# A change to a kernel

A Trainium2 kernel in raw Bass. Each change is traced through the code before it is run; then its result is given, and at the end why.

## The inputs

From the reference program:

~~~python
kernel_name = 'mk_adaln_ffn_d1_seqx_r8_489a11'
~~~

The reference program's inputs, by name, type and shape:

~~~text
x: float32 [8, 128, 256]
cond_2048: float32 [8, 256]
L0_cond_ada_w: float32 [256, 1536]
L0_cond_ada_b: float32 [1536]
L0_cond_qkv_w: float32 [256, 6144]
L0_cond_qkv_b: float32 [6144]
L0_cond_out_w: float32 [2048, 256]
L0_cond_out_b: float32 [256]
L0_cond_ffn_w1: float32 [256, 1024]
L0_cond_ffn_b1: float32 [1024]
L0_cond_ffn_w2: float32 [1024, 256]
L0_cond_ffn_b2: float32 [256]
L0_ffn_W_fc: float32 [1024, 256]
L0_ffn_W_proj: float32 [256, 1024]
~~~

## The kernel

This version passes the check below. Parts that the changes do not touch are left out, as marked.

~~~python
from contextlib import ExitStack
import concourse.bass as bass
from concourse import mybir
F32 = mybir.dt.float32
F32R = mybir.dt.float32r
BF16 = mybir.dt.bfloat16
ALU = mybir.AluOpType
ACT = mybir.ActivationFunctionType
AX = mybir.AxisListType
P = 128
B = 8
D = 256
KD = D // P
H = 16
HG = 4
NG = H // HG
SQ = 4
NQ = B // SQ
TQ = SQ * P
HID = 1024
NC = HID // P
UG = NQ * HG
NU = NG * UG
# ... lines 24 to 30 left out
NA = 6 * KD
QB, KB, VB = NA, NA + H, NA + 2 * H
# ... lines 33 to 37 left out
def adaln_block(nc, x, cond, ada_w, ada_b, qkv_w, qkv_b, out_w, out_b, ffn_w1, ffn_b1, ffn_w2, ffn_b2,
                w_fc, w_proj, out):
    ctx = ExitStack()
    with ctx:
# ... lines 42 to 51 left out
        raw_qk = sb("raw_qk", [P, 2 * KD, HG * P])
        raw_v = sb("raw_v", [P, KD, HG * P])
        raw_o = sb("raw_o", [P, HG, D])
        raw_w2 = sb("raw_w2", [P, NC * D // 2])
        wqk_hi = sb("wqk_hi", [P, 2 * KD, HG * P], F32R)
        wqk_lo = sb("wqk_lo", [P, 2 * KD, HG * P], F32R)
        wv_hi = sb("wv_hi", [P, KD, HG * P], F32R)
        wv_lo = sb("wv_lo", [P, KD, HG * P], F32R)
        wo_hi = sb("wo_hi", [P, HG, D], F32R)
        wo_lo = sb("wo_lo", [P, HG, D], F32R)
        w1_hi = sb("w1_hi", [P, KD * HID], F32R)
        w1_lo = sb("w1_lo", [P, KD * HID], F32R)
        w2_hi = sb("w2_hi", [P, NC * D], F32R)
        w2_lo = sb("w2_lo", [P, NC * D], F32R)
        v_hi = sb("v_hi", [P, B, HG * P], F32R)
        v_lo = sb("v_lo", [P, B, HG * P], F32R)
        q_hi = sb("q_hi", [P, TQ], F32R)
        q_lo = sb("q_lo", [P, TQ], F32R)
# ... lines 70 to 73 left out
        o_hi = sb("o_hi", [P, TQ], F32R)
        o_lo = sb("o_lo", [P, TQ], F32R)
# ... lines 76 to 89 left out
        t_w = sb("t_w", [P, NG, 2 * PIECE], BF16)
# ... lines 91 to 95 left out
        neg_half = sb("neg_half", [P, SQ])
# ... lines 97 to 100 left out
        scratch = sb("scratch", [P, SQ])
        ones = sb("ones", [P, 2], F32R)
        ms = sb("ms", [P, B])
        rms = sb("rms", [P, B])
# ... lines 105 to 114 left out
        h2_hi, h2_lo = (q_hi, k_hi), (q_lo, k_lo)
        w1_chunks, wv_chunks, wo_chunks = (
            tuple(t.rearrange("p (c t) -> p c t", t=TQ) for t in (hi, lo)) for hi, lo in (
# ... lines 118 to 120 left out
        w1T = wqk_hi[:, :, :].rearrange("p a b -> p (a b)")
        w2T = wqk_lo[:, :, :].rearrange("p a b -> p (a b)")
        pv_left = hbuf[:, 0, :]
        bank = [ctx.enter_context(nc.psum_tensor(f"bank{n}", [P, TQ], F32)) for n in range(BO)]
        pv_pair = ctx.enter_context(nc.psum_tensor("pv_pair", [P, 2 * TQ], F32))
        bank += [pv_pair[:, 0:TQ], pv_pair[:, TQ:2 * TQ]]
        bank += [ctx.enter_context(nc.psum_tensor(f"bank{n}", [P, TQ], F32)) for n in range(BY, 8)]
        pv_main, pv_rest = (pv_pair[:, :].rearrange("p (s x t) -> p s x t", s=SQ, x=2)[:, :, n, :] for n in range(2))
# ... lines 129 to 133 left out
        zeroed, ident_set, half_set = sem("zeroed"), sem("ident_set"), sem("half_set")
# ... lines 135 to 138 left out
        mod_a, mod_d, xs_hi, xs_lo = sem("mod_a"), sem("mod_d"), sem("xs_hi"), sem("xs_lo")
# ... lines 140 to 142 left out
        q_mm, k_mm, s_mm, t_mm, v_mm, pv_mm, out_mm = (
            sem(n) for n in ("q_mm", "k_mm", "s_mm", "t_mm", "v_mm", "pv_mm", "out_mm"))
        q_h, k_h, exp_done, p_h, o_h, v_h = (sem(n) for n in ("q_h", "k_h", "exp_done", "p_h", "o_h", "v_h"))
        o_main = sem("o_main")
        max_done, nb_done, rinv_done, q_l, k_l, p_l, o_l, v_l, y_acc = (
            sem(n) for n in ("max_done", "nb_done", "rinv_done", "q_l", "k_l", "p_l", "o_l", "v_l", "y_acc"))
# ... lines 149 to 155 left out
        wt_mm, w1T_done, w2T_done = sem("wt_mm"), sem("w1T_done"), sem("w2T_done")
        relu_done = sem("relu_done")
        z_mm, r_done, r_h, r_l, sq_done, sq_sum, sum_h, sum_l, sum_mm, y3_mm, fin = (
            sem(n) for n in ("z_mm", "r_done", "r_h", "r_l", "sq_done", "sq_sum", "sum_h", "sum_l", "sum_mm", "y3_mm", "fin"))
        ones_set, ms_done, rms_done = sem("ones_set"), sem("ms_done"), sem("rms_done")
        block = ctx.enter_context(nc.Block())
        qkv_v = qkv_w.rearrange("(k p) (s g n) -> g s p k n", p=P, s=3, g=NG)
        out_v = out_w.rearrange("(g a p) d -> g p a d", g=NG, a=HG)
        w2_v = ffn_w2.rearrange("(n c p) d -> n p c d", n=2, p=P)
        fc_v = w_fc.rearrange("(g n p) d -> g p n d", g=NG, p=P)
        proj_v = w_proj.rearrange("(m p) (g c) -> g p m c", p=P, g=NG)
# ... lines 167 to 173 stand in the diff
        def group_units(G, js, last=False):
            for j in js:
                g, jj = (G, j) if j < UG else (G + 1, j - UG)
                vs = V_AT.get(jj, ())
                if last and jj in (5, 6):
                    vs = ()
                yield g, jj, vs, not (last and jj == UG - 1)
        def cols(quad, s=None):
            return slice(quad * TQ, (quad + 1) * TQ) if s is None else slice((quad * SQ + s) * P, (quad * SQ + s + 1) * P)
        def hidden(quad, c):
            if quad == 1:
                return v_hi[:, c, :], v_lo[:, c, :]
            if c < 4:
                return tuple(t[:, c, :] for t in w1_chunks)
            return tuple(t[:, c % 2, :] for t in (wv_chunks if c < 6 else wo_chunks))
        @block.sync
        def _(sp):
            sp.dma_start(xt[:, 0:SQ, :], x[0:SQ].rearrange("b t d -> t b d")).then_inc(x_in[0], 16)
            sp.dma_start(crow, cond).then_inc(cond_in, 16)
            sp.dma_start(arow, ada_b.rearrange("(n p) -> n p", p=P)).then_inc(arow_in, 16)
            sp.dma_start(ada_w1, ada_w[:, 0:2 * D].rearrange("(k p) n -> p k n", p=P)).then_inc(ada1_in, 16)
            sp.dma_start(xt[:, SQ:B, :], x[SQ:B].rearrange("b t d -> t b d")).then_inc(x_in[1], 16)
# ... lines 196 to 205 left out
            with sp.Fori(0, NG - 1) as G:
# ... lines 207 to 209 left out
                sp.wait_ge(wqk_l, HG * G + HG)
# ... lines 211 to 223 left out
            sp.wait_ge(wqk_l, HG * NG)
# ... lines 225 to 227 left out
            for b in range(B):
                sp.wait_ge(fin, b + 1)
# ... lines 230 to 232 left out
        def _(pool):
            nc.gpsimd.memset(ident[:, :], 0.0).then_inc(zeroed, 1)
            nc.gpsimd.memset(neg_half[:, :], -0.5).then_inc(half_set, 1)
# ... lines 236 to 238 left out
            def lo_part(lo, raw, hi, hi_sem, count, lo_sem):
                pool.wait_ge(hi_sem, count)
                nc.gpsimd.tensor_tensor(lo, raw, hi.bitcast(F32), ALU.subtract).then_inc(lo_sem, 1)
            def wv_lo_part(k, count):
                lo_part(wv_lo[:, k, :], raw_v[:, k, :], wv_hi[:, k, :], wv_h, count, wv_l)
            def wqk_lo_part(a, count):
                s = slice(a * P, (a + 1) * P)
                lo_part(wqk_lo[:, :, s], raw_qk[:, :, s], wqk_hi[:, :, s], wqk_h, count, wqk_l)
            def wo_lo_part(n, count):
                s = slice(2 * n, 2 * n + 2)
                lo_part(wo_lo[:, s, :], raw_o[:, s, :], wo_hi[:, s, :], wo_h, count, wo_l)
            def w1_lo_part(n):
                s = slice(n * TQ, (n + 1) * TQ)
                lo_part(w1_lo[:, s], raw_w1[:, s], w1_hi[:, s], w1_h, n + 1, w1_l)
            def w2_lo_part(n):
                s, r = slice(n * TQ, (n + 1) * TQ), slice(n % 2 * TQ, (n % 2 + 1) * TQ)
                lo_part(w2_lo[:, s], raw_w2[:, r], w2_hi[:, s], w2_h, n + 1, w2_l)
            def rstd_of(e):
                s = slice(e * SQ, (e + 1) * SQ)
                pool.wait_ge(mv_done, e + 1)
                nc.gpsimd.tensor_scalar(var_eps[:, s], mv[:, s, 1], LN_EPS, 1.0, ALU.add, ALU.mult).then_inc(ve_done, 1)
                if e == 0:
                    pool.wait_ge(half_set, 1)
                pool.wait_ge(ve_done, e + 1)
                nc.gpsimd.tensor_tensor(rstd[:, s], var_eps[:, s], neg_half[:, :], ALU.pow).then_inc(rstd_done, 1)
# ... lines 264 to 271 left out
            def ternary_values(G):
                pool.wait_ge(t_q, G + 1)
                dst = t_w[:, G, :] if isinstance(G, int) else t_w[:, bass.ds(G, 1), :].rearrange("p g n -> p (g n)")
# ... lines 275 to 277 left out
            def unit(G, j, last=False):
                normalise(UG * G + j, j)
                if j == 0:
                    wqk_lo_part(3, HG * G + 4)
# ... lines 282 to 285 left out
                if last:
# ... lines 287 to 289 left out
                    if j == UG - 2:
# ... lines 291 to 296 left out
                if j == 5:
                    wqk_lo_part(0, HG * G + HG + 1)
                    wqk_lo_part(1, HG * G + HG + 2)
                if j == 6:
                    wqk_lo_part(2, HG * G + HG + 3)
# ... lines 302 to 309 left out
                unit(0, j)
            with pool.Fori(0, NG - 1) as G:
                for g, j, _, _ in group_units(G, range(2, UG + 2)):
                    unit(g, j)
                    if j == 0:
                        ternary_signs(G)
                    if j == 1:
                        ternary_values(G)
            for j in range(2, UG):
                unit(NG - 1, j, last=True)
            ternary_signs(NG - 1)
            rstd_of(3)
            ternary_values(NG - 1)
            for quad in range(NQ):
                for c in range(1, NC):
                    pool.wait_ge(sq_done, NC * quad + c + 1)
                    if c > 1:
                        pool.wait_ge(sq_sum, (NC - 1) * quad + c - 1)
                    nc.gpsimd.tensor_tensor(h2_sum[:, quad, :], h2_sum[:, quad, :], h2[:, c % 2, :], ALU.add).then_inc(sq_sum, 1)
                pool.wait_ge(ms_done, quad + 1)
                nc.gpsimd.tensor_tensor(rms[:, quad * SQ:(quad + 1) * SQ], ms[:, quad * SQ:(quad + 1) * SQ], neg_half[:, :],
                                        ALU.pow).then_inc(rms_done, 1)
        @block.scalar
        def _(act):
            def hi_part(hi, raw, hi_sem):
                nc.scalar.activation(hi, raw, ACT.Copy).then_inc(hi_sem, 1)
            def wv_hi_part(k, loaded):
                act.wait_ge(wv_in, loaded)
                hi_part(wv_hi[:, k, :], raw_v[:, k, :], wv_h)
            def wqk_hi_part(a, loaded):
                act.wait_ge(wqk_in, loaded)
                hi_part(wqk_hi[:, :, a * P:(a + 1) * P], raw_qk[:, :, a * P:(a + 1) * P], wqk_h)
            def wo_hi_part(n, loaded):
                act.wait_ge(wo_in, loaded)
                hi_part(wo_hi[:, 2 * n:2 * n + 2, :], raw_o[:, 2 * n:2 * n + 2, :], wo_h)
            def modulate(e, shift, scale, src):
# ... lines 346 to 348 left out
                if e >= 1:
                    act.wait_ge(xs_lo, KD * e)
# ... lines 351 to 356 left out
                hi_part(x_hi[:, 0, cols(quad)], xfull[:, 0, :], xs_hi)
                act.wait_ge(mod_d, e + 1)
                hi_part(x_hi[:, 1, cols(quad)], xfull[:, 1, :], xs_hi)
            def biased_hi(hi, psum, at, ready, count, hi_sem):
                act.wait_ge(ready, count)
                act.nop(nofuse=True)
                nc.scalar.activation(hi, psum, ACT.Identity, bias=bias[:, bass.ds(at, 1)]).then_inc(hi_sem, 1)
            def v_hi_part(b, count, src=BV):
                act.wait_ge(v_mm, count)
                hi_part(v_hi[:, b, :], bank[src][:, :], v_h)
            def p_hi_part(i):
                act.wait_ge(t_mm, i + 1)
                hi_part(p_split[:, :, 0, :], bank[BV][:, :].rearrange("p (s t) -> p s t", s=SQ), p_h)
            def o_hi_part(G, j):
                biased_hi(o_hi[:, :].rearrange("p (s t) -> p s t", s=SQ), pv_main, HG * G + VB + j % HG, pv_mm, UG * G + j + 1, o_h)
            def before(G, j):
                return (G, j - 1) if j else (G - 1, UG - 1)
            def unit(G, j, vs, more, last=False):
                i = UG * G + j
                if not (isinstance(i, int) and i == 0):
                    p_hi_part(i - 1)
                act.wait_ge(nb_done, i + 1)
                for s in range(SQ):
                    e = nc.scalar.activation(prob[:, j % 2, s, :], bank[BS][:, s * P:(s + 1) * P], ACT.Exp,
                                             bias=nbias[:, j % 2, s:s + 1], scale=SCALE,
                                             accum_out=rowsum[:, j % 2, s:s + 1])
                e.then_inc(exp_done, 1)
                if more:
                    G1, j1 = (G, j + 1) if j < UG - 1 else (G + 1, 0)
                    biased_hi(q_hi[:, :], bank[BQ][:, :], HG * G1 + QB + j1 % HG, q_mm, i + 2, q_h)
                    biased_hi(k_hi[:, :], bank[BK][:, :], HG * G1 + KB + j1 % HG, k_mm, i + 2, k_h)
# ... lines 388 to 393 left out
                if not last:
# ... lines 395 to 404 left out
                else:
                    if j == 2:
                        act.wait_ge(tern_in, 32 * NG)
                        nc.scalar.activation(t_bf[:, :], t_raw[:, :, :].rearrange("p a b -> p (a b)"), ACT.Copy).then_inc(t_cast, 1)
                    if j in W2_AT:
                        n = W2_AT[j]
                        act.wait_ge(w2_in, 16 * (n // 2 + 1))
                        hi_part(w2_hi[:, n * TQ:(n + 1) * TQ], raw_w2[:, n % 2 * TQ:(n % 2 + 1) * TQ], w2_h)
                    for n in W1_AT.get(j, ()):
                        act.wait_ge(w1_in, 16)
                        s = slice(n * TQ, (n + 1) * TQ)
# ... lines 416 to 421 stand in the diff
                    v_hi_part(vs[1], v_count(G, j, 1), BQ)
            wqk_hi_part(0, 32)
            for k in range(KD):
                wv_hi_part(k, 16)
            modulate(0, SHIFT1, SCALE1, bank[0:2])
            wqk_hi_part(1, 32)
            modulate(1, SHIFT1, SCALE1, bank[6:8])
            act.wait_ge(small_cp, 3)
            biased_hi(q_hi[:, :], bank[BQ][:, :], QB, q_mm, 1, q_h)
            biased_hi(k_hi[:, :], bank[BK][:, :], KB, k_mm, 1, k_h)
            v_hi_part(0, 1)
            wqk_hi_part(2, 32)
            unit(0, 0, (), True)
            for b in range(1, SQ):
                v_hi_part(b, b + 1, V_FIRST[b])
            unit(0, 1, V_AT[1], True)
            with act.Fori(0, NG - 1) as G:
                for g, j, vs, more in group_units(G, range(2, UG + 2)):
# ... lines 440 to 448 stand in the diff
                    m = nc.scalar.activation(yT[:, c, cols(quad)], bank[2 + c][:, :], ACT.Copy)
                m.then_inc(xrT_done, 1)
            modulate(2, SHIFT2, SCALE2, bank[0:2])
            o_hi_part(NG - 1, UG - 1)
            def ffn1_gelu(quad, c):
                n = NC * quad + c
                act.wait_ge(f1_mm, n + 1)
                if n >= 2:
                    act.wait_ge(h_l, n - 1)
                nc.scalar.activation(hbuf[:, n % 2, :], bank[n % 2][:, :], ACT.Gelu,
                                     bias=bias[:, F1B + c:F1B + c + 1]).then_inc(gelu_done, 1)
                act.wait_ge(gelu_done, n + 1)
                hi_part(v_hi[:, c, :], hbuf[:, n % 2, :], h_h)
            def x3_hi(quad):
                for k in range(KD):
                    act.wait_ge(x3_done, KD * quad + k + 1)
                    hi_part(x_hi[:, k, cols(quad)], xfull[:, k, :], xs_hi)
            for c in range(NC):
                ffn1_gelu(0, c)
                if c == 6:
                    copy_xrT(0)
            modulate(3, SHIFT2, SCALE2, bank[BO:BO + 2])
            copy_xrT(1)
            act.wait_ge(half_set, 1)
            nc.scalar.activation(ones[:, :], neg_half[:, 0:2], ACT.Copy, scale=-2.0).then_inc(ones_set, 1)
            for c in range(NC):
# ... lines 475 to 483 stand in the diff
                if n >= 2:
                    act.wait_ge(r_done, n - 1)
                nc.scalar.activation(relu[:, n % 2, :], bank[n % 2][:, :], ACT.Relu).then_inc(relu_done, 1)
            def ternary_hidden(quad, c):
                n = NC * quad + c
                act.wait_ge(r_done, n + 1)
                hi_part(hidden(quad, c)[0], hbuf[:, n % 2, :], r_h)
                if c:
                    if c > 2:
                        act.wait_ge(sq_sum, (NC - 1) * quad + c - 2)
                    elif quad:
                        act.wait_ge(sq_sum, (NC - 1) * quad)
                    dst = h2[:, c % 2, :]
                else:
                    dst = h2_sum[:, quad, :]
                nc.scalar.activation(dst, hbuf[:, n % 2, :], ACT.Square).then_inc(sq_done, 1)
            def sum_hi(quad):
                act.wait_ge(sq_sum, (NC - 1) * (quad + 1))
                hi_part(h2_hi[quad][:, :], h2_sum[:, quad, :], sum_h)
            relu_of(0, 0)
            for c in range(NC):
# ... lines 505 to 512 stand in the diff
                if c + 1 < NC:
                    relu_of(1, c + 1)
                ternary_hidden(1, c)
            sum_hi(1)
        @block.vector
        def _(dve):
            nc.vector.memset(yT[:, :, :], 0.0).then_inc(y_acc, 1)
            dve.wait_ge(ident_set, 1)
            nc.vector.tensor_copy(ident_bf[:, :], ident[:, :]).then_inc(ident_set, 1)
            def stats_of(e, src):
# ... lines 523 to 544 left out
            def modulate(e, shift, scale, src):
# ... lines 546 to 548 left out
                if e:
                    dve.wait_ge(xs_lo, KD * e)
# ... lines 551 to 557 left out
            def split_lo(quad, count):
                for k in range(KD):
                    dve.wait_ge(xs_hi, count + k + 1)
                    nc.vector.tensor_tensor(x_lo[:, k, cols(quad)], xfull[:, k, :], x_hi[:, k, cols(quad)].bitcast(F32),
                                            ALU.subtract).then_inc(xs_lo, 1)
            def biased_lo(lo, psum, at, hi, ready, count, lo_sem):
                dve.wait_ge(ready, count)
                nc.vector.scalar_tensor_tensor(out=lo[:, :], in0=psum[:, :], scalar=bias[:, bass.ds(at, 1)],
                                               in1=hi[:, :].bitcast(F32), op0=ALU.add, op1=ALU.subtract).then_inc(lo_sem, 1)
            def plain_lo(lo, psum, hi, ready, count, lo_sem):
                dve.wait_ge(ready, count)
                nc.vector.tensor_tensor(lo, psum, hi.bitcast(F32), ALU.subtract).then_inc(lo_sem, 1)
            def v_lo_part(b, count, src=BV):
                plain_lo(v_lo[:, b, :], bank[src][:, :], v_hi[:, b, :], v_h, count, v_l)
            def p_lo_part(i):
                plain_lo(p_split[:, :, 1, :], bank[BV][:, :].rearrange("p (s t) -> p s t", s=SQ), p_split[:, :, 0, :], p_h, i + 1, p_l)
            def o_lo_part(G, j, left=pv_left):
                i = UG * G + j
                dve.wait_ge(o_h, i + 1)
                if not isinstance(i, int) or i:
                    dve.wait_ge(o_l, i)
                left, hi, lo = (t.rearrange("p (s t) -> p s t", s=SQ) for t in (left, o_hi[:, :], o_lo[:, :]))
                nc.vector.scalar_tensor_tensor(out=left, in0=pv_main, scalar=bias[:, bass.ds(HG * G + VB + j % HG, 1)],
                                               in1=hi.bitcast(F32), op0=ALU.add, op1=ALU.subtract).then_inc(o_main, 1)
                dve.wait_ge(o_main, i + 1)
                nc.vector.tensor_tensor(lo, pv_rest, left, ALU.add).then_inc(o_l, 1)
            def before(G, j, n):
                return (G, j - n) if j >= n else (G - 1, UG + j - n)
            def accumulate(i, G, quad, last=False):
                dve.wait_ge(out_mm, i + 1)
                dve.wait_ge(y_acc, NQ * G + quad + 1)
                for c in range(KD):
                    y = yT[:, c, cols(quad)]
                    if last:
                        m = nc.vector.scalar_tensor_tensor(out=y, in0=bank[BY + c][:, :], scalar=bias[:, OB + c:OB + c + 1], in1=y,
                                                           op0=ALU.add, op1=ALU.add)
# ... lines 594 to 596 left out
                if last:
# ... lines 598 to 612 left out
            def ternary_compare(G, sign):
                dve.wait_ge(t_thrd, G + 1)
                w = t_bf[:, :].rearrange("p (s c) -> p s c", c=GROUP)
                dst = (t_up if sign > 0 else t_dn)[:, :].rearrange("p (s c) -> p s c", c=GROUP)
                nc.vector.scalar_tensor_tensor(out=dst, in0=w, scalar=float(sign), in1=t_thr[:, :].unsqueeze(2).broadcast_to([P, NS, GROUP]),
                                               op0=ALU.mult, op1=ALU.is_gt).then_inc(t_cmp, 1)
            def add_residual(quad):
                dve.wait_ge(gt_mm, quad + 1)
                for n in range(2):
                    s = slice(quad * SQ + 2 * n, quad * SQ + 2 * n + 2)
# ... lines 623 to 625 left out
            def unit(G, j, vs, more, last=False):
                i = UG * G + j
                first = isinstance(i, int) and i == 0
# ... lines 629 to 633 left out
                if not isinstance(i, int) or i >= 2:
                    o_lo_part(*before(G, j, 2))
# ... lines 636 to 639 left out
                if more:
                    G1, j1 = (G, j + 1) if j < UG - 1 else (G + 1, 0)
                    biased_lo(q_lo, bank[BQ], HG * G1 + QB + j1 % HG, q_hi, q_h, i + 2, q_l)
                    if last and j == UG - 2:
                        add_residual(0)
                    biased_lo(k_lo, bank[BK], HG * G1 + KB + j1 % HG, k_hi, k_h, i + 2, k_l)
                if vs:
                    v_lo_part(vs[0], v_count(G, j, 0))
                if j == 5:
                    accumulate(i - 2, G, 0, last)
                if j == 1 and not (isinstance(G, int) and G == 0):
                    accumulate(i - 2, G - 1, 1)
                if last and j == UG - 2:
                    dve.wait_ge(xr_done, 1)
                    stats_of(2, xr)
                if last and j == UG - 1:
# ... lines 656 to 662 stand in the diff
            dve.wait_ge(x_in[0], 16)
            stats_of(0, xt)
            dve.wait_ge(small_t, 1)
            nc.vector.tensor_copy(condT[:, :, :], bank[7][:, 0:KD * B].rearrange("p (k b) -> p k b", k=KD)).then_inc(small_cp, 1)
            dve.wait_ge(small_t, 2)
            nc.vector.tensor_copy(bias[:, 0:NA], bank[6][:, 0:NA]).then_inc(small_cp, 1)
            normalise(0, xt)
            dve.wait_ge(x_in[1], 16)
            stats_of(1, xt)
            def ada_part(n, c0, c1, s0):
# ... lines 673 to 685 left out
            biased_lo(q_lo, bank[BQ], QB, q_hi, q_h, 1, q_l)
            biased_lo(k_lo, bank[BK], KB, k_hi, k_h, 1, k_l)
            v_lo_part(0, 1)
            ada_part(1, GATE1, NA, SCALE2)
            unit(0, 0, (), True)
            for b in range(1, SQ):
                v_lo_part(b, b + 1, V_FIRST[b])
            unit(0, 1, V_AT[1], True)
            with dve.Fori(0, NG - 1) as G:
                for g, j, vs, more in group_units(G, range(2, UG + 2)):
# ... lines 696 to 705 stand in the diff
                plain_lo(v_lo[:, c, :], hbuf[:, n % 2, :], v_hi[:, c, :], h_h, n + 1, h_l)
            def x3_steps(quad):
                def gate(c):
                    def step():
                        if c == 0:
                            dve.wait_ge(f2_mm, quad + 1)
                            dve.wait_ge(xs_lo, KD * (4 + quad))
                        nc.vector.scalar_tensor_tensor(
                            out=xfull[:, c, :].rearrange("p (s t) -> p s t", s=SQ), in0=bank[BY + c][:, :].rearrange("p (s t) -> p s t", s=SQ),
                            scalar=bias[:, F2B + c:F2B + c + 1], in1=seq_scale(GATE2 + c, quad),
# ... lines 716 to 720 left out
                        dve.wait_ge(xrT_done, quad + 1)
                        nc.vector.tensor_tensor(xfull[:, c, :], xfull[:, c, :], yT[:, c, cols(quad)], ALU.add).then_inc(x3_done, 1)
                    return step
                return gate(0), gate(1), residual(0), residual(1)
            for c in range(NC):
                h_lo_part(0, c)
                if c == 2:
                    add_residual(1)
                    dve.wait_ge(xr_done, 2)
                    stats_of(3, xr)
# ... lines 731 to 736 stand in the diff
                if c == 0:
                    gate0()
                if c == 1:
                    gate1()
                if c == 2:
                    residual0()
# ... lines 743 to 748 stand in the diff
                dve.wait_ge(relu_done, n + 1)
                if n >= 2:
                    dve.wait_ge(sq_done, n - 1)
                    dve.wait_ge(r_l, n - 1)
                else:
                    dve.wait_ge(h_l, 2 * NC - 1 + n)
                nc.vector.tensor_tensor(hbuf[:, n % 2, :], r, r, ALU.mult).then_inc(r_done, 1)
            def ternary_r_lo(quad, c):
                n = NC * quad + c
                hi, lo = hidden(quad, c)
                plain_lo(lo, hbuf[:, n % 2, :], hi, r_h, n + 1, r_l)
            def sum_lo(quad):
                plain_lo(h2_lo[quad][:, :], h2_sum[:, quad, :], h2_hi[quad][:, :], sum_h, quad + 1, sum_l)
            def mean_squares(quad):
                dve.wait_ge(sum_mm, quad + 1)
                nc.vector.tensor_scalar(ms[:, quad * SQ:(quad + 1) * SQ],
                                        bank[(BY, BO)[quad]][:, 0:2 * SQ].rearrange("p (s x) -> p s x", x=2)[:, :, 0],
                                        1.0 / HID, RMS_EPS, ALU.mult, ALU.add).then_inc(ms_done, 1)
            def finish(b):
                dve.wait_ge(y3_mm, b + 1)
                dve.wait_ge(rms_done, b // SQ + 1)
# ... lines 770 to 801 stand in the diff
            sum_lo(1)
            mean_squares(1)
            for b in range(SQ, B):
                finish(b)
        @block.tensor
        def _(pe):
            def split_mm(dst, terms, start=True, stop=True):
                for n, (ah, al, bh, bl) in enumerate(terms):
                    nc.tensor.matmul(dst, ah, bh, start=start and n == 0, stop=False)
                    nc.tensor.matmul(dst, ah, bl, start=False, stop=False)
# ... lines 812 to 816 left out
            def qk_products(G, j):
                a, quad = j % HG, j // HG
                pe.wait_ge(wqk_l, HG * G + a + 1)
# ... lines 820 to 825 left out
            def scores(i, first):
# ... lines 827 to 829 left out
                for s in range(SQ):
                    t = slice(s * P, (s + 1) * P)
                    m = split_mm(bank[BS][:, t], [(q_hi[:, t], q_lo[:, t], k_hi[:, t], k_lo[:, t])])
                m.then_inc(s_mm, 1)
            def transpose_p(i, j, blocks=None):
                pe.wait_ge(norm_done, i + 1)
                if blocks is not None:
                    pe.wait_ge(v_l, blocks)
                for s in range(SQ):
                    m = nc.tensor.transpose(bank[BV][:, s * P:(s + 1) * P], prob[:, j % 2, s, :], ident[:, :])
                m.then_inc(t_mm, 1)
# ... lines 841 to 846 stand in the diff
                    at = 2 * s * P
                    nc.tensor.matmul(pv_pair[:, at:at + 2 * P], v_hi[:, b, h], p_split[:, s, :, :].rearrange("p x t -> p (x t)"),
                                     start=True, stop=False)
                    m = nc.tensor.matmul(pv_pair[:, at:at + P], v_lo[:, b, h], p_split[:, s, 0, :], start=False, stop=True)
                m.then_inc(pv_mm, 1)
            def out_product(G, j):
                a, quad = j % HG, j // HG
                pe.wait_ge(o_l, UG * G + j + 1)
                pe.wait_ge(wo_l, 2 * G + 1 + a // 2)
                if a == 0:
                    pe.wait_ge(y_acc, NQ * G + quad + 1)
                for c in range(KD):
                    m = split_mm(bank[BY + c][:, :], [(wo_hi[:, a, c * P:(c + 1) * P], wo_lo[:, a, c * P:(c + 1) * P],
                                                       o_hi[:, :], o_lo[:, :])], start=a == 0, stop=a == HG - 1)
                m.then_inc(out_mm, 1)
            def before(G, j, n):
                return (G, j - n) if j >= n else (G - 1, UG + j - n)
            def unit(G, j, vs, more, extra=None):
                i = UG * G + j
                known = isinstance(i, int)
                blocks = UG * G + SQ + {2: 2, 3: 4, 6: 6, 7: 8}[j] if j in ((2, 3) if known and G == NG - 1 else (2, 3, 6, 7)) else None
                scores(i, known and i == 0)
                if not known or i >= 1:
                    transpose_p(i - 1, (j - 1) % 2, None if blocks is None else blocks - 1)
                if more:
                    if blocks is not None:
                        pe.wait_ge(v_l, blocks)
# ... lines 874 to 879 stand in the diff
                    v_block(VG, vs[0])
                if not known or i >= 2:
# ... lines 882 to 891 stand in the diff
                    pe.wait_ge(q_l, i + 2)
                    v_block(VG, vs[1], BQ)
            pe.wait_ge(ident_set, 1)
            pe.wait_ge(cond_in, 16)
            for k in range(KD):
                m = nc.tensor.transpose(bank[7][:, k * B:(k + 1) * B], crow[:, k * P:(k + 1) * P], ident[0:B, 0:B])
            m.then_inc(small_t, 1)
            pe.wait_ge(arow_in, 16)
            nc.tensor.transpose(bank[6][:, 0:NA], arow, ident[0:NA, 0:NA]).then_inc(small_t, 1)
            def ada_product(c0, c1, w):
# ... lines 902 to 906 left out
            def transpose_x(e, dst):
                pe.wait_ge(xn_done, e + 1)
                src = xn if e < NQ else xn2
                for k in range(KD):
                    for s in range(SQ):
                        m = nc.tensor.transpose(dst[k][:, s * P:(s + 1) * P], src[:, s, k * P:(k + 1) * P], ident[:, :])
                m.then_inc(xt_done, 1)
# ... lines 914 to 921 left out
            pe.wait_ge(xs_lo, KD)
# ... lines 923 to 931 left out
            for b in range(1, SQ):
                if V_FIRST[b] == BY:
                    pe.wait_ge(xs_lo, 2 * KD)
# ... lines 935 to 937 left out
            with pe.Fori(0, NG - 1) as G:
                for g, j, vs, more in group_units(G, range(2, UG + 2)):
# ... lines 940 to 953 left out
            def transpose_y0():
                pe.wait_ge(o_l, NU - 3)
                transpose_y(0)
            for g, j, vs, more in group_units(NG - 1, range(2, UG), last=True):
                unit(g, j, vs, more, extra=transpose_y0 if j == UG - 2 else None)
            out_product(NG - 1, UG - 2)
            pv(NG - 1, UG - 1)
            def ffn1(quad, c):
# ... lines 962 to 964 left out
                split_mm(bank[n % 2][:, :],
                         [(w1_hi[:, k * HID + c * P:k * HID + (c + 1) * P], w1_lo[:, k * HID + c * P:k * HID + (c + 1) * P],
                           x_hi[:, k, cols(quad)], x_lo[:, k, cols(quad)]) for k in range(KD)]).then_inc(f1_mm, 1)
            def ffn2_chunk(quad, n, c):
                if c == 0:
                    pe.wait_ge(h_l, NC * quad + n + 1)
                w = slice(n * D + c * P, n * D + (c + 1) * P)
# ... lines 972 to 978 left out
            pe.wait_ge(xs_lo, 3 * KD)
            pe.wait_ge(w1_l, 4)
            for c in range(NC):
                ffn1(0, c)
                if c == 0:
                    out_product(NG - 1, UG - 1)
# ... lines 985 to 989 left out
            pe.wait_ge(y_acc, NQ * NG + 1)
# ... lines 991 to 996 left out
            pe.wait_ge(xs_lo, 4 * KD)
            fc = t_w[:, :, 0:PIECE].rearrange("p g (n d) -> p g n d", n=2)
            proj = t_w[:, :, PIECE:2 * PIECE].rearrange("p g (m c) -> p g m c", m=2)
            def transpose_fc(k):
# ... lines 1001 to 1003 left out
                m.then_inc(wt_mm, 1)
            def transpose_proj(half):
# ... lines 1006 to 1011 left out
                m.then_inc(wt_mm, 1)
            for c in range(NC):
                ffn1(1, c)
                if c == 3:
                    pe.wait_ge(t_done, NG)
# ... lines 1017 to 1021 left out
                    transpose_proj(c - 5)
            def ternary1(quad, c):
                n = NC * quad + c
                if n >= 2:
                    pe.wait_ge(relu_done, n - 1)
                for k in range(KD):
                    w = w1T[:, k * HID + c * P:k * HID + (c + 1) * P]
                    for part in (x_hi, x_lo):
                        m = nc.tensor.matmul(bank[n % 2][:, :], w, part[:, k, cols(quad)],
                                             start=k == 0 and part is x_hi, stop=k == KD - 1 and part is x_lo)
                m.then_inc(z_mm, 1)
# ... lines 1033 to 1040 stand in the diff
                    if c == NC - 1:
                        m.then_inc(y3_mm, 1)
            def sum_squares(quad):
                pe.wait_ge(sum_l, quad + 1)
                for s in range(SQ):
                    for n, part in enumerate((h2_hi[quad], h2_lo[quad])):
                        m = nc.tensor.matmul(bank[(BY, BO)[quad]][:, 2 * s:2 * s + 2], part[:, s * P:(s + 1) * P], ones[:, :],
# ... lines 1048 to 1076 stand in the diff
            ternary2(1, NC - 1, range(SQ))
_INS = ['x', 'cond_2048', 'L0_cond_ada_w', 'L0_cond_ada_b', 'L0_cond_qkv_w', 'L0_cond_qkv_b', 'L0_cond_out_w',
        'L0_cond_out_b', 'L0_cond_ffn_w1', 'L0_cond_ffn_b1', 'L0_cond_ffn_w2', 'L0_cond_ffn_b2',
        'L0_ffn_W_fc', 'L0_ffn_W_proj']
_OUTS = [((8, 128, 256), 'float32')]
def kernel(**inputs):
    import numpy as _np
    import concourse.bacc as _bacc
    from concourse import mybir as _mybir
    from concourse.bass_utils import run_bass_kernel_spmd as _run
    nc = _bacc.Bacc("TRN2", target_bir_lowering=False, num_devices=1)
# ... lines 1088 to 1098 left out
~~~

## The check

Each version is built for the chip and then run in the instruction-level simulator with its race detector on. The run must end, and the outputs must be finite and agree with the reference within bounds. A version can fail by a data race, a semaphore race, a deadlock, NaN or inf, wrong values, a read of memory that it has not written, or a refusal by the build. The simulator fills memory that was never written with NaN and refuses most reads of bytes that still belong to an earlier tile.

## Change 1, to the kernel above

~~~diff
--- before.py
+++ after.py
@@ -167,7 +167,7 @@
         V_AT = {1: (4, 5), 2: (6, 7), 5: (0, 1), 6: (2, 3)}
         W1_AT = {4: (0, 1), 5: (2,), 6: (3,)}
         W2_AT = {2: 0, 3: 1, 6: 2, 7: 3}
-        Y3 = (2, 3, 4, 5, 2, 3, 7, 6)
+        Y3 = (2, 3, 4, 5, 7, 2, 3, 6)
         V_FIRST = (BV, BO, BO + 1, BY)
         def v_count(G, j, n):
             return UG * G + SQ + 2 * {1: 0, 2: 1, 5: 2, 6: 3}[j] + n + 1
@@ -416,6 +416,10 @@
                         hi_part(w1_hi[:, s], raw_w1[:, s], w1_h)
                 if vs:
                     v_hi_part(vs[0], v_count(G, j, 0))
+                if last and j == UG - 1:
+                    act.wait_ge(half_set, 1)
+                    nc.scalar.activation(scratch[:, :], neg_half[:, :], ACT.Gelu)
+                    p_hi_part(i)
                 if not (isinstance(i, int) and i == 0):
                     o_hi_part(*before(G, j))
                 if vs:
@@ -440,9 +444,6 @@
                     unit(g, j, vs, more)
             for g, j, vs, more in group_units(NG - 1, range(2, UG), last=True):
                 unit(g, j, vs, more, last=True)
-            act.wait_ge(half_set, 1)
-            nc.scalar.activation(scratch[:, :], neg_half[:, :], ACT.Gelu)
-            p_hi_part(NU - 1)
             def copy_xrT(quad):
                 act.wait_ge(xrt_mm, quad + 1)
                 for c in range(KD):
@@ -475,9 +476,6 @@
                 ffn1_gelu(1, c)
                 if c == 4:
                     x3_hi(0)
-            for n in range(2):
-                act.wait_ge(wt_mm, n + 1)
-                hi_part(w1T[:, n * HID:(n + 1) * HID], bank[2 + n][:, :].bitcast(BF16), w1T_done)
             def relu_of(quad, c):
                 n = NC * quad + c
                 act.wait_ge(z_mm, n + 1)
@@ -505,8 +503,7 @@
                 if c + 1 < NC:
                     relu_of(0, c + 1)
                 ternary_hidden(0, c)
-                if c == 5:
-                    x3_hi(1)
+            x3_hi(1)
             sum_hi(0)
             relu_of(1, 0)
             for c in range(NC):
@@ -656,7 +653,7 @@
                     normalise(2, xr)
                 if j == 3:
                     ternary_scale(G)
-                if j in (4, 7):
+                if j in (4, 7) and not (last and j == UG - 1):
                     ternary_compare(G, 1 if j == 4 else -1)
                 if vs:
                     v_lo_part(vs[1], v_count(G, j, 1), BQ)
@@ -696,10 +693,11 @@
                     unit(g, j, vs, more)
             for g, j, vs, more in group_units(NG - 1, range(2, UG), last=True):
                 unit(g, j, vs, more, last=True)
+            o_lo_part(NG - 1, UG - 2)
             p_lo_part(NU - 1)
-            o_lo_part(NG - 1, UG - 2)
             modulate(2, SHIFT2, SCALE2, bank[0:2])
             o_lo_part(NG - 1, UG - 1, h2[:, 0, :])
+            ternary_compare(NG - 1, -1)
             accumulate(NU - 1, NG - 1, 1, last=True)
             def h_lo_part(quad, c):
                 n = NC * quad + c
@@ -731,6 +729,10 @@
                 if c == 5:
                     normalise(3, xr)
             modulate(3, SHIFT2, SCALE2, bank[BO:BO + 2])
+            def copy_wT(n):
+                dve.wait_ge(wt_mm, n + 1)
+                nc.vector.tensor_copy((w1T, w2T)[n // 2][:, n % 2 * HID:(n % 2 + 1) * HID],
+                                      bank[2 + n][:, :].bitcast(BF16)).then_inc((w1T_done, w2T_done)[n // 2], 1)
             gate0, gate1, residual0, residual1 = x3_steps(0)
             for c in range(NC):
                 h_lo_part(1, c)
@@ -743,6 +745,8 @@
                     residual1()
                 if c == 5:
                     split_lo(0, KD * 4)
+                if c in (4, 6):
+                    copy_wT(c // 2 - 2)
             def ternary_r(quad, c):
                 n = NC * quad + c
                 r = relu[:, n % 2, :]
@@ -770,32 +774,28 @@
                 nc.vector.scalar_tensor_tensor(out=xr[:, b, :], in0=bank[Y3[b]][:, 0:D], scalar=rms[:, b:b + 1],
                                                in1=xt[:, b, :], op0=ALU.mult, op1=ALU.add).then_inc(fin, 1)
             for n in range(2):
-                dve.wait_ge(wt_mm, 2 + n + 1)
-                nc.vector.tensor_copy(w2T[:, n * HID:(n + 1) * HID], bank[4 + n][:, :].bitcast(BF16)).then_inc(w2T_done, 1)
+                copy_wT(2 + n)
             gate0, gate1, residual0, residual1 = x3_steps(1)
             for c in range(NC):
                 ternary_r(0, c)
                 if c:
                     ternary_r_lo(0, c - 1)
-                if c == 5:
-                    gate0()
-                    gate1()
-                if c == 6:
-                    residual0()
-                    residual1()
             ternary_r_lo(0, NC - 1)
+            gate0()
+            residual0()
+            gate1()
+            residual1()
             split_lo(1, KD * 5)
             for c in range(NC):
                 ternary_r(1, c)
                 if c:
                     ternary_r_lo(1, c - 1)
-                if c == 1:
+                if c == 2:
                     sum_lo(0)
-                if c == 3:
+                if c == 5:
                     mean_squares(0)
-                if c == 5:
-                    finish(0)
-                    finish(1)
+                if c >= 6:
+                    finish(c - 6)
             ternary_r_lo(1, NC - 1)
             finish(2)
             finish(3)
@@ -841,6 +841,8 @@
             def pv(G, j):
                 a, quad = j % HG, j // HG
                 pe.wait_ge(p_l, UG * G + j + 1)
+                if isinstance(G, int) and UG * G + j == NU - 2:
+                    pe.wait_ge(o_l, NU - 2)
                 pe.wait_ge(v_l, UG * G + SQ * (quad + 1))
                 for s in range(SQ):
                     b, h = quad * SQ + s, slice(a * P, (a + 1) * P)
@@ -874,6 +876,13 @@
                     qk_products(*((G, j + 1) if j < UG - 1 else (G + 1, 0)))
                 if extra:
                     extra()
+                if known and i == NU - 1:
+                    pv(*before(G, j, 1))
+                    pe.wait_ge(p_l, i)
+                    transpose_p(i, j % 2)
+                    transpose_x(2, bank[0:2])
+                    out_product(*before(G, j, 2))
+                    return
                 VG = G + 1 if j in (5, 6) else G
                 if vs:
                     pe.wait_ge(p_l, i)
@@ -882,10 +891,6 @@
                     out_product(*before(G, j, 2))
                 if extra:
                     pe.wait_ge(xr_done, 1)
-                if known and i == NU - 1:
-                    transpose_x(2, bank[0:2])
-                    pe.wait_ge(p_l, i)
-                    transpose_p(i, j % 2)
                 if not known or i >= 1:
                     pv(*before(G, j, 1))
                 if vs:
@@ -1033,8 +1038,8 @@
             def ternary2(quad, c, seqs):
                 pe.wait_ge(r_l, NC * quad + c + 1)
                 for s in seqs:
-                    if quad and c == 0 and s < 2:
-                        pe.wait_ge(fin, s + 1)
+                    if quad and c == 0 and s in (1, 2):
+                        pe.wait_ge(fin, s)
                     for n, part in enumerate(hidden(quad, c)):
                         m = nc.tensor.matmul(bank[Y3[quad * SQ + s]][:, 0:D], part[:, s * P:(s + 1) * P], w2T[:, c * D:(c + 1) * D],
                                              start=c == 0 and n == 0, stop=c == NC - 1 and n == 1)
@@ -1048,29 +1053,33 @@
                                              start=n == 0, stop=n == 1)
                 m.then_inc(sum_mm, 1)
             pe.wait_ge(x3_done, KD)
+            pe.wait_ge(xs_lo, 5 * KD)
+            pe.wait_ge(w1T_done, 2)
+            T1_AT = {0: (0,), 1: (1,), 2: (2, 3), 3: (4,), 4: (5,), 5: (6,), 6: (7,), 7: ()}
             for n in range(NC):
                 ffn2_chunk(1, n, 0)
                 ffn2_chunk(1, n, 1)
-                if n == 2:
-                    pe.wait_ge(xs_lo, 5 * KD)
-                    pe.wait_ge(w1T_done, 2)
+                if n == 0:
                     pe.wait_ge(gelu_done, 2 * NC)
-                if n >= 2:
-                    ternary1(0, n - 2)
+                for c in T1_AT[n]:
+                    ternary1(0, c)
             pe.wait_ge(w2T_done, 2)
             for c in range(NC):
-                if c < 2:
-                    ternary1(0, c + NC - 2)
-                ternary2(0, c, range(0, 1))
+                ternary2(0, c, range(0, 2))
             pe.wait_ge(xs_lo, 6 * KD)
             pe.wait_ge(ones_set, 1)
+            LAG = 3
             for c in range(NC):
                 ternary1(1, c)
-                ternary2(0, c, range(1, SQ))
-                if c == 2:
+                ternary2(0, c, range(2, SQ))
+                if c >= LAG:
+                    ternary2(1, c - LAG, range(0, 1))
+                if c == 4:
                     sum_squares(0)
             pe.wait_ge(ms_done, 1)
-            for c in range(NC - 1):
+            for c in range(NC - LAG):
+                ternary2(1, c, range(1, SQ))
+            for c in range(NC - LAG, NC - 1):
                 ternary2(1, c, range(SQ))
             pe.wait_ge(fin, 3)
             sum_squares(1)
~~~

### Trace

1. Diff in order.
 - `Y3`: PSUM banks for sequences 4 to 7 become 7, 2, 3, 6.
 - ScalarE: the Gelu warm-up and `p_hi_part(31)` move into the last unit, ahead of `o_hi_part` for unit 30.
 - ScalarE loses its two `w1T` copies; `x3_hi(1)` moves from c == 5 to after the quad 0 loop.
 - VectorE: the last `ternary_compare` moves after `o_lo_part(31)`; `o_lo_part(30)` goes ahead of `p_lo_part(31)`.
 - VectorE: `copy_wT(n)` serves banks 2 to 5 into `w1T`, `w2T`, with `w1T_done`, `w2T_done`.
 - VectorE: the quad 1 gates and residuals move behind the quad 0 loop. `sum_lo(0)` goes from c == 1 to 2, `mean_squares(0)` from c == 3 to 5, and `finish(0)`, `finish(1)` to c == 6, 7.
 - TensorE: `pv(30)` gains an `o_l` wait; the last unit is reordered.
 - TensorE: `ternary2` has new `fin` waits; `ternary1`/`ternary2` have a new interleave with `LAG = 3`; `sum_squares(0)` goes to c == 4.

2. Constants: UG = 8, NU = 32, NC = 8, SQ = 4, KD = 2. `bank[2 + n]` for n = 0..3 is banks 2 to 5.

3. Last attention unit, i = 31. TensorE: `scores(31)`, `transpose_p(30)`, `pv(30)`, wait `p_l` >= 31, `transpose_p(31)`, `transpose_x(2)`, `out_product(29)`. Can `pv(30)` overwrite `pv_pair` while unit 29's output is still being read? `pe.wait_ge(o_l, NU - 2)` asks for 30, which the VectorE `o_lo_part(29)` posts; that follows `o_h` 30, so both readers are finished.

4. Can ScalarE's `p_hi_part(31)` overwrite `p_split` under `pv(30)`? It waits for `t_mm` >= 32, from `transpose_p(31)`, which TensorE issues after `pv(30)`. The Trainium skill's TensorE page says matmuls start and complete in program order, so the increment covers `pv(30)`.

5. Does this tail cycle? `o_hi_part(30)` follows `p_hi_part(31)`, which needs `transpose_p(31)`, whose `norm_done` 32 needs unit 31's softmax. VectorE then runs `o_lo_part(30)` on `o_h` 31 and `p_lo_part(31)` on `p_h` 32, and TensorE's `out_product(30)` gets `o_l` 31. No printed edge runs backwards. The Gelu warm-up reads `neg_half` behind `half_set`. The moved compare delays the final sign work; its remaining waits are in omitted lines.

6. `copy_wT`. VectorE reads a bank as 1024 bf16 into `HID` = 1024 float32r columns, and VectorE may read PSUM at any dtype. `copy_wT(0)` and `(1)` run at c = 4 and 6 on `wt_mm` 1 and 2; `(2)`, `(3)` on 3 and 4. TensorE waits `w1T_done` 2 before `ternary1(0, 0)` and `w2T_done` 2 before `ternary2`. The `h_lo_part(1, c)` work feeding this needs `ffn1`, issued earlier, and the hidden state has eight `v_hi` slots, so waiting before `ffn2_chunk(1, ...)` makes no printed cycle.

7. `T1_AT` covers c = 0..7 once each. c = 3 at n = 2 waits `relu_done` 2, c = 7 waits 6. These depend on VectorE `ternary_r(0, ...)`, ScalarE squares and Pool sums of quad 0, none of which needs `f2_mm` 2 now that the gates follow the loop. `gelu_done` 16 precedes the first reuse of banks 0 and 1.

8. `Y3` banks. Sequence 4 in bank 7: `xs_lo` 12 follows `gate1`, which read that bank. Sequence 5 in bank 2: s = 1 waits `fin` 1. Sequence 6 in bank 3: s = 2 waits `fin` 2. Sequence 7 in bank 6: `ms_done` 1 covers the read of `sum_squares(0)`. `sum_squares(1)` in bank 4 waits `fin` 3. The interleaved accumulations use different banks, and the `LAG` loops give each sequence all eight chunks.

9. Can VectorE reach `mean_squares(0)` at quad 1, c = 5? The body begins with `ternary_r(1, 5)`, n = 13: `dve.wait_ge(sq_done, n - 1)`, so `sq_done` >= 12. Each `ternary_hidden` posts one `sq_done`: quad 0 gives 8, (1, 0) gives 9, (1, 1) gives 10, (1, 2) gives 11, and the 12th is the square of (1, 3).

10. What does that square need? For c = 3 ScalarE executes `act.wait_ge(sq_sum, (NC - 1) * quad + c - 2)` = 7 + 1 = 8. For (1, 0) the c == 0 branch has no such wait; for c = 1 and 2 the `elif quad` wait is 7, which quad 0's sums supply. So the first three squares pass and (1, 3) needs the eighth sum.

11. Who posts `sq_sum` 8? Only Pool's add `.then_inc(sq_sum, 1)`. Quad 0, c = 1..7, posts seven. Then, inside the same quad loop, `pool.wait_ge(ms_done, quad + 1)` with quad = 0 asks for `ms_done` 1, followed by the `rms` power. Only after that does quad 1, c = 1 post the eighth.

12. Who posts `ms_done` 1? Only `mean_squares(0)` on VectorE, now at c == 5, behind `ternary_r(1, 5)` on the same in-order queue. The ring is closed: VectorE at c = 5 waits for `sq_done` 12; ScalarE's square (1, 3) waits for `sq_sum` 8; Pool waits for `ms_done` 1; that increment stands behind VectorE's wait.

13. Was the earlier position free of this? At c == 3, n = 11 needs `sq_done` 10, the square of (1, 1), which needs only `sq_sum` 7. Then `mean_squares(0)` released Pool. At c = 4, n = 12 needs 11, the square of (1, 2), also satisfied by 7. At 5 the count first requires a quad 1 sum, so the move creates the cycle.

14. Could `sum_squares(0)` at TensorE c == 4 be a separate block? It follows `ternary2(1, 1, ...)`, needing `r_l` 10, which VectorE posts at c = 2, the same trip as `sum_lo(0)`. `sum_mm` 1 is therefore obtainable; the stop is solely at step 12. `finish(0)` at c = 6 is never reached.

15. The remaining accesses found closing edges in the printed lines, with some waits in omitted lines. The ring uses four fully printed waits with exact counts and does not depend on timing, so it holds on every schedule. Forecast: a deadlock in the second ternary quad, with no output `fin` ever posted.

Verdict before the run: it deadlocks (chance of passing: 3 in 100).

### Result

The version failed with a data race.

~~~text
RaceCondition: Single-core race (core 0)
WRITE(o_hi) without proper synchronization with prior op READ(o_hi) which is PE instruction #1576, but this WRITE is only synchronized with PE instructions through #1562.
Prior Instruction I-3053 :  PE Matmult out=[dt.float32@bank7_set:[[512, 128], [1, 512]]] in=[dt.float32r@o_hi_set:[[512, 128], [1, 512]], dt.float32r@wo_lo_set+384:[[1024, 128], [1, 128]]] start_tensor_calc=False stop_tensor_calc=False tile_size=(128, 128) tile_position=(0, 0)  update:S[out_mm]++1
Current Instruction I-906 : ACT Activation out=[dt.float32r@o_hi_set:[[512, 128], [1, 512]]] in=[dt.float32@pv_pair_set:[[1024, 128], [256, 4], [1, 128]], dt.float32@bias_set+58:[[72, 128], [1, 1]], 1, 0] func=ActivationFunctionType.Identity  update:S[o_h]++1
~~~

## Trying a fix

The ScalarE write at bias offset 58 = HG * 3 + VB + 2 is `o_hi_part` for unit 30. PE #1576, reading `wo_lo` at 384 (a = 1, c = 1), ends `out_product` for unit 29. ScalarE is ordered only through PE #1562, likely the transpose behind its `t_mm` wait. The change issues `pv(*before(G, j, 1))` ahead of that product in unit 31, so `pv_mm` 31 no longer implies that `o_hi` is free. One repair is to supply `out_mm` 30 before the write; a wait on ScalarE keeps the new TensorE order, and `o_h` 31 carries the ordering to `o_lo`. Separately, steps 9 to 12 hold: the ring through `sq_done` 12, `sq_sum` 8 and `ms_done` 1 would stop the repaired run, so `mean_squares(0)` must precede `ternary_r(1, 5)`.

~~~diff
--- before.py
+++ after.py
@@ -421,4 +421,5 @@
                     nc.scalar.activation(scratch[:, :], neg_half[:, :], ACT.Gelu)
                     p_hi_part(i)
+                    act.wait_ge(out_mm, i - 1)
                 if not (isinstance(i, int) and i == 0):
                     o_hi_part(*before(G, j))
@@ -793,5 +794,5 @@
                 if c == 2:
                     sum_lo(0)
-                if c == 5:
+                if c == 4:
                     mean_squares(0)
                 if c >= 6:
~~~

With i = 31 the wait asks for 30, which unit 29's product posts without needing `o_h` 31, so no cycle arises. At c = 4, `ternary_r` needs only `sq_done` 11, and `sum_mm` 1 needs `sum_l` 1 and `r_l` 10, both posted earlier; Pool then proceeds. The moved gates, residuals and weight copies rest on left-out waits and could still hide a fault, but the printed counts agree. Chance of passing: 83 in 100.

The patched version passed the check.

The pass confirms the two lines together; no run tested `c == 4` alone, and the patched version was not run on a chip. The wait cures the race, and the overlap of `o_hi_part` 30 beside `out_product` 29 that it takes away was the race itself. TensorE could instead issue `out_product` 29 before `pv(30)`, as it did before the change. "must precede" is false: Pool's `ms_done` wait could move behind later sums. "needs only `sq_done` 11" omits `relu_done` 13 and `r_l` 11.

## Why change 1 failed

The deciding rule is the message's: a write must be ordered after the prior read. Before the change, TensorE issued `out_product(29)` ahead of `pv(30)`, so ScalarE's wait for `pv_mm` 31 also covered that read.

The result on a chip could be wrong too (not run): the Trainium skill's architecture page calls unsynchronised access to one memory a real hazard, and `out_product(29)` could multiply unit 30's values.

The trace in hindsight. Step 3 listed "`transpose_x(2)`, `out_product(29)`" behind `pv(30)`, but tested only `pv_pair`. Step 4 tested only `p_split`, and step 5 looked for cycles, letting `o_hi_part(30)` and `o_lo_part(30)` run without asking who still reads `o_hi` and `o_lo`. Step 15's "The remaining accesses found closing edges" was therefore false. Its "four fully printed waits" are three: on `sq_done`, `sq_sum` and `ms_done`.

Steps 9 to 13 recount correctly: the ring stands in the failing version, but later than the race, and no run shows it. The patched version does not have it: `mean_squares(0)` at c == 4 comes before the wait for `sq_done` 12.

To carry over. When a consumer on an in-order queue moves behind an instruction whose increment used to cover it, check every buffer it reads for a later writer that waits only on that increment. A deadlock found further on does not replace that check.
